# A change to a kernel

A Trainium2 kernel in Tile for eight cores. Each change is traced through the code before it is run; then its result is given, and at the end why.

## The inputs

From the reference program:

~~~python
kernel_name = 'mk_adj_resnorm_d2_adj_r2_9dc927'
~~~

The reference program's inputs, by name, type and shape, before any split over the cores:

~~~text
x: bfloat16 [4096, 128]
adj: bfloat16 [4096, 4096]
L0_gnn_gat_W: bfloat16 [3, 128, 128]
L0_gnn_gat_a: bfloat16 [3, 256, 1]
L0_gnn_edge_Wih: bfloat16 [384, 128]
L0_gnn_edge_Whh: bfloat16 [384, 128]
L0_gnn_edge_bih: bfloat16 [384]
L0_gnn_edge_bhh: bfloat16 [384]
L0_gnn_node_Wih: bfloat16 [384, 128]
L0_gnn_node_Whh: bfloat16 [384, 128]
L0_gnn_node_bih: bfloat16 [384]
L0_gnn_node_bhh: bfloat16 [384]
L1_gnn_W: bfloat16 [128, 128]
~~~

## The kernel

This version passes the check below. Parts that the changes do not touch are left out, as marked.

~~~python
from contextlib import ExitStack
import concourse.bass as bass
from concourse.expressions import RuntimeValue
from concourse import mybir
from concourse.masks import make_identity
BF = mybir.dt.bfloat16
F32 = mybir.dt.float32
ALU = mybir.AluOpType
AF = mybir.ActivationFunctionType
AX = mybir.AxisListType
PSUM = bass.MemoryType.PSUM
N, H, NH = 4096, 128, 3
RPC = N // 8
NT = RPC // 128
NJ = N // 128
KW = 32
HK = NH * KW
STEP = 64.0
SIG = 11.0
SHIFT = 34.74771391695638
FLOOR = 2.1e-14
TWO66 = float(2 ** 66)
EPS = 1e-5
SPAN = (KW - 1) * STEP + 56.0
MASKED = -9e15
# ... lines 26 to 68 left out
        t, _, k, v = cand[0]
# ... lines 70 to 106 left out
def input_shard_spec():
    return {}
def kernel(tc, ins, outs):
# ... lines 110 to 115 left out
    with ExitStack() as ctx:
        cst = ctx.enter_context(tc.tile_pool(name="cst", bufs=1))
        big = ctx.enter_context(tc.tile_pool(name="big", bufs=1))
        ps = ctx.enter_context(tc.tile_pool(name="ps", bufs=1, space=PSUM))
        ctx.enter_context(tc.manual_schedule())
        ph1 = ExitStack()
        natp = ph1.enter_context(tc.tile_pool(name="natp", bufs=1))
        def bank(b, nm, shape=(128, RPC), dt=F32):
            return ps.tile(list(shape), dt, tag=f"b{b}", name=nm)
        xb = [big.tile([128, 4, 128], BF, name=f"xb{r}") for r in range(8)]
        nat = [natp.tile([128, NT, 512], BF, name=f"nat{r}") for r in range(8)]
        def load_x(r, eng):
            blk = (pid + r) % 8
            eng.dma_start(out=xb[r][:], in_=x[bass.ds(blk * 512, 512), :].rearrange("(p t) h -> p t h", t=4))
        def load_adj(r, eng):
            blk = (pid + r) % 8
            return eng.dma_start(out=nat[r][:], in_=adj[bass.ds(pid * RPC, RPC), bass.ds(blk * 512, 512)].rearrange("(p t) c -> p t c", t=NT))
        rows = cst.tile([18, 128], BF, name="rows")
        gw = cst.tile([128, NH, 128], BF, name="gw")
        wn = cst.tile([128, 13, 128], BF, name="wn")
        epst = cst.tile([128, 1], F32, name="epst")
        scr = cst.tile([128, 1], F32, name="scr")
# ... lines 138 to 149 left out
        idb = cst.tile([128, 128], BF, name="idb")
        idf = cst.tile([128, 128], F32, name="idf")
        nid = cst.tile([128, 128], BF, name="nid")
        kst = cst.tile([128, KW], F32, name="kst")
        ckp = cst.tile([128, KW], F32, name="ckp")
        onesb = cst.tile([128, 1], BF, name="onesb")
# ... lines 156 to 162 left out
        Dm = cst.tile([HK, NH, KW], BF, name="Dm")
# ... lines 164 to 166 left out
        pk0 = cst.tile([HK, 1], F32, name="pk0")
        k31 = cst.tile([HK, 1], F32, name="k31")
        neg1 = cst.tile([HK, 1], F32, name="neg1")
# ... lines 170 to 173 left out
        sel6 = cst.tile([6, NH, 128], BF, name="sel6")
        for h in range(NH):
            nc.gpsimd.tensor_tensor(sel6[:, h, :], idb[0:6, h:h + 1].to_broadcast([6, 128]), idb[0:6, NH + h:NH + h + 1].to_broadcast([6, 128]), ALU.add)
        hmk = cst.tile([HK, NH], F32, name="hmk")
# ... lines 178 to 180 left out
        hmb = cst.tile([HK, NH], BF, name="hmb")
        nc.gpsimd.tensor_scalar(hmb[:], hmk[:], k31[:], None, ALU.mult)
        colp = bank(0, "colp", (128, 1024), BF)
        nc.tensor.transpose(colp[:, 0:6], rows[0:6, :], idb[0:6, 0:6])
        gwp = bank(2, "gwp", (128, 1024), BF)
        for h in range(NH):
            nc.tensor.transpose(gwp[:, h * 128:(h + 1) * 128], gw[:, h, :], idb[:])
        xtp = bank(1, "xtp", (128, 1024), BF)
        for t in range(4):
            nc.tensor.transpose(xtp[:, t * 128:(t + 1) * 128], xb[0][:, t, :], idb[:])
        acol = cst.tile([128, 6], BF, name="acol")
        nc.vector.tensor_copy(acol[:], colp[:, 0:6])
        gwT = cst.tile([128, NH, 128], BF, name="gwT")
        nc.vector.tensor_copy(gwT[:].rearrange("p a b -> p (a b)"), gwp[:, 0:384])
        xT = cst.tile([128, 512], BF, name="xT")
        nc.scalar.copy(xT[:], xtp[:, 0:512])
        wap = bank(3, "wap", (128, 6))
        for h in range(NH):
            nc.tensor.matmul(wap[:, 2 * h:2 * h + 2], lhsT=gwT[:, h, :], rhs=acol[:, 2 * h:2 * h + 2], start=True, stop=True)
        wab = cst.tile([128, 2, 6], BF, name="wab")
        nc.vector.tensor_copy(wab[:, 0, :], wap[:])
        nc.vector.tensor_tensor(wab[:, 1, :], wap[:], wab[:, 0, :], ALU.subtract)
        up = bank(4, "up", (128, NT, 12))
        for t in range(NT):
            nc.tensor.matmul(up[:, t, :], lhsT=xT[:, t * 128:(t + 1) * 128], rhs=wab[:].rearrange("p a b -> p (a b)"), start=True, stop=True)
        u32 = cst.tile([128, NT, 6], F32, name="u32")
        uo = cst.tile([128, NT, 2, 6], BF, name="uo")
        nc.vector.tensor_reduce(u32[:], up[:].rearrange("p t (a s) -> p t s a", a=2), AX.X, ALU.add)
        nc.vector.tensor_copy(uo[:, :, 0, :], u32[:])
        u_last = nc.vector.tensor_tensor(uo[:, :, 1, :], u32[:], uo[:, :, 0, :], ALU.subtract)
        ub_all = cst.tile([128, 16, NT * 12], BF, name="ub_all")
# ... lines 212 to 217 left out
        ub = cst.tile([128, NJ, 12], BF, name="ub")
        for r in range(4, 8):
            d = load_adj(r, nc.sync)
            if r == 4:
                tc.add_manual_dep(d.ins, u_last.ins.name, mybir.DependencyInfo(mybir.DependencyClass.Sync, mybir.DependencyReason.DATA), reason="keep the queue short until u is sent")
# ... lines 223 to 227 left out
        At = [big.tile([128, 2, RPC], BF, name=f"At{q}") for q in range(NJ // 2)]
        Pt = [natp.tile([128, 2, RPC], BF, name=f"Pt{q}") for q in range(NJ // 2)]
        mn = cst.tile([128, NJ // 2], F32, name="mn")
        def At_(jt):
            return At[jt // 2][:, jt % 2, :]
        def Pt_(jt):
            return Pt[jt // 2][:, jt % 2, :]
        dnm = cst.tile([128, NT, 128], F32, name="dnm")
        dn = cst.tile([128, NT], F32, name="dn")
        dnp1 = cst.tile([128, NT], F32, name="dnp1")
        dnh = cst.tile([128, NT], BF, name="dnh")
        pu = bank(5, "pu", (128, NT, 12))
        def gather_u(r):
            for jj in range(4):
                jt = 4 * r + jj
                for t in range(NT):
                    nc.tensor.matmul(pu[:, t, :], lhsT=Pt_(jt)[:, t * 128:(t + 1) * 128], rhs=ub[:, jt, :], start=(jt == 0 and t == 0), stop=(jt == NJ - 1), skip_group_check=True)
        nsp = bank(4, "nsp")
        def gather_x(j0, j1):
            for jt in range(j0, j1):
                nc.tensor.matmul(nsp[:], lhsT=xb[jt // 4][:, jt % 4, :], rhs=At_(jt), start=(jt == 0), stop=(jt == NJ - 1))
        rsp = bank(7, "rsp", (128, NT))
        def row_sums(j0, j1):
            for jt in range(j0, j1):
                for t in range(NT):
                    nc.tensor.matmul(rsp[:, t:t + 1], lhsT=At_(jt)[:, t * 128:(t + 1) * 128], rhs=onesb[:], start=(jt == 0 and t == 0), stop=(jt == NJ - 1), skip_group_check=True)
        for r in range(8):
            natv = nat[r][:].rearrange("p t (q s) -> p t s q", s=4)
            if r == 0:
                for t in range(NT):
                    sq = natv[:, t, t, :]
                    nc.vector.tensor_tensor(dnm[:, t, :], sq, idb[:], ALU.mult)
                    nc.vector.tensor_tensor(sq, sq, nid[:], ALU.mult)
            for s in range(2):
                q = 2 * r + s
                tp = bank(q % 4, f"atp{q}", (128, 2, 512), BF)
                for b in range(2):
                    for t in range(NT):
                        nc.tensor.transpose(tp[:, b, t * 128:(t + 1) * 128], natv[:, t, 2 * s + b, :], idb[:])
                nc.vector.tensor_scalar(At[q][:], tp[:], 1.0, None, ALU.mult, ALU.min, accum_out=mn[:, q:q + 1])
                if q % 2 == 0 or q % 4 == 1:
                    nc.scalar.activation(Pt[q][:], tp[:], AF.Sign)
                else:
                    nc.vector.tensor_scalar(Pt[q][:], At[q][:], 0.0, None, ALU.is_gt)
            if r == 1:
                nc.vector.tensor_copy(ub[:].rearrange("p j c -> p (j c)"), ub_all[:].rearrange("p a b -> p (a b)")[:, bass.ds(pid * (NT * 12), NJ * 12)])
            if r == 3:
                nc.vector.tensor_reduce(dn[:], dnm[:], AX.X, ALU.add)
                nc.vector.tensor_scalar(dnp1[:], dn[:], 1.0, None, ALU.add)
                nc.vector.tensor_copy(dnh[:], dn[:])
            if 2 <= r < 7:
                gather_u(r - 2)
                row_sums(4 * r - 8, 4 * r - 4)
            if r == 7:
                gather_u(5)
                gather_u(6)
            if 3 <= r < 7:
                gather_x(2 * r - 6, 2 * r - 4)
        gather_u(7)
        e_own = cst.tile([128, NT, 4], F32, name="e_own")
        etmp = cst.tile([128, NT, NH], F32, name="etmp")
        mn1 = cst.tile([128, 1], F32, name="mn1")
        nc.vector.tensor_reduce(mn1[:], mn[:], AX.X, ALU.min)
        nc.vector.tensor_scalar(e_own[:, :, 3:4].rearrange("p t c -> p (t c)"), mn1[:].to_broadcast([128, NT]), 0.0, -1e30, ALU.is_lt, ALU.mult)
        nc.vector.tensor_reduce(etmp[:], pu[:].rearrange("p t (a h s) -> p s t h a", a=2, s=2)[:, 0], AX.X, ALU.add)
        nc.vector.scalar_tensor_tensor(e_own[:, :, 0:NH], etmp[:], 0.2, etmp[:], ALU.mult, ALU.max)
        e_all = cst.tile([128, 16, NT * 4], F32, name="e_all")
# ... lines 295 to 300 left out
        wT = cst.tile([128, 13, 128], BF, name="wT")
        for k in range(4):
            tp = bank((6, 1, 3, 0)[k], f"wtp{k}", (128, 1024), BF)
            for g in range(3):
                nc.tensor.transpose(tp[:, g * 128:(g + 1) * 128], wn[:, 3 * k + g, :], idb[:])
            if k == 0:
                nc.tensor.transpose(tp[:, 384:512], wn[:, 12, :], idb[:])
            nc.vector.tensor_copy(wT[:, 3 * k:3 * k + 3, :].rearrange("f a b -> f (a b)").rearrange("f (p g) -> f g p", g=3), tp[:, 0:384].rearrange("f (g p) -> f g p", g=3))
            if k == 0:
                nc.scalar.copy(wT[:, 12, :], tp[:, 384:512])
        row_sums(20, NJ)
        rsum = cst.tile([128, NT], F32, name="rsum")
        gather_x(8, 10)
        mp = bank(2, "mp", (128, 1024), BF)
        nc.tensor.transpose(mp[:, 512:530], rows[:], idb[0:18, 0:18])
        for t in range(NT):
            nc.tensor.transpose(mp[:, t * 128:(t + 1) * 128], dnh[:, t:t + 1].to_broadcast([128, 128]), idb[:])
        bia = cst.tile([128, 12], F32, name="bia")
        nc.scalar.copy(bia[:], mp[:, 518:530])
        dnb = cst.tile([128, RPC], BF, name="dnb")
        nc.scalar.copy(dnb[:], mp[:, 0:512])
        brz = cst.tile([128, 2, 2], F32, name="brz")
        for g in range(2):
            nc.gpsimd.tensor_tensor(brz[:, g, :], bia[:, 6 * g:6 * g + 2], bia[:, 6 * g + 3:6 * g + 5], ALU.add)
        efl = e_all[:].rearrange("p a b -> p (a b)")
        em1 = cst.tile([128, NH], F32, name="em1")
        em2 = cst.tile([128, 1], F32, name="em2")
        emx = cst.tile([128, NH], F32, name="emx")
        nc.vector.tensor_tensor(rsum[:], rsp[:], dnp1[:], ALU.add)
        nc.vector.tensor_reduce(em1[:], efl[:, 0:128].rearrange("p (j h) -> p h j", h=4)[:, 0:NH], AX.X, ALU.max)
        nc.vector.tensor_reduce(em2[:], efl[:, 0:128], AX.X, ALU.min)
        emp = bank(0, "emp", (128, NH, 128))
        for h in range(NH):
            nc.tensor.transpose(emp[:, h, :], em1[:, h:h + 1].to_broadcast([128, 128]), idf[:])
        hnp = bank(1, "hnp")
        nc.tensor.matmul(hnp[:], lhsT=wT[:, 11, :], rhs=xT[:], start=True, stop=True)
        hep = bank(3, "hep")
        nc.tensor.matmul(hep[:], lhsT=wT[:, 5, :], rhs=xT[:], start=True, stop=True)
        emq = bank(5, "emq", (128, 128))
        nc.tensor.transpose(emq[:], em2[:].to_broadcast([128, 128]), idf[:])
        hn = cst.tile([128, RPC], BF, name="hn")
        he = cst.tile([128, RPC], BF, name="he")
        nc.scalar.activation(hn[:], hnp[:], AF.Identity, bias=bia[:, 11:12])
        nc.scalar.activation(he[:], hep[:], AF.Identity, bias=bia[:, 5:6])
        wgi = cst.tile([128, NH, 3, 128], BF, name="wgi")
        wgps = []
        for h in range(NH):
            wp = bank((2, 6, 7)[h], f"wgp{h}", (128, 384))
            nc.tensor.matmul(wp[:], lhsT=gwT[:, h, :], rhs=wT[:, 6:9, :].rearrange("p a b -> p (a b)"), start=True, stop=True)
            wgps.append(wp)
        nc.scalar.copy(wgi[:, 1].rearrange("p a b -> p (a b)"), wgps[1][:])
        gather_x(10, 18)
        dg = cst.tile([128, NT, 128], BF, name="dg")
        ej = cst.tile([128, NJ, 4], F32, name="ej")
        nc.vector.tensor_copy(ej[:].rearrange("p a b -> p (a b)"), efl[:, bass.ds(pid * (NT * 4), 8 * NT * 4)])
        nc.vector.tensor_reduce(emx[:], emp[:], AX.X, ALU.max)
        epj = ej[:, :, 0:NH]
        xe = cst.tile([128, NJ, NH], F32, name="xe")
        nc.vector.tensor_tensor(xe[:], epj, emx[:].unsqueeze(1).to_broadcast([128, NJ, NH]), ALU.subtract)
        sw = bank(6, "sw", (HK, RPC))
        wpool = ph1.enter_context(tc.tile_pool(name="wpool", bufs=4))
        wTy, args, wws, wtps = {}, {}, {}, {}
        CH = [(0, 2), (2, 4)] + [(4 * c, 4 * c + 4) for c in range(1, 8)]
        nC = len(CH)
        def w_arg(c):
            j0, j1 = CH[c]
            n = (j1 - j0) * NH
            arg = args[c] = wpool.tile([128, 4 * NH, KW], F32, tag="arg", name=f"arg{c}")
            xec = xe[:, j0:j1, :].rearrange("p j h -> p (j h)")
            nc.vector.tensor_tensor(arg[:, 0:n], xec.unsqueeze(2).to_broadcast([128, n, KW]), ckp[:].unsqueeze(1).to_broadcast([128, n, KW]), ALU.add)
            nc.vector.tensor_scalar(arg[:, 0:n], arg[:, 0:n], SHIFT, None, ALU.min)
        def w_exp(c):
            n = (CH[c][1] - CH[c][0]) * HK
            ww = wws[c] = wpool.tile([128, 4, HK], BF, tag="ww", name=f"ww{c}")
            nc.scalar.activation(ww[:].rearrange("p j k -> p (j k)")[:, 0:n], args[c][:].rearrange("p j k -> p (j k)")[:, 0:n], AF.Exp)
        def w_mm(c):
            j0, j1 = CH[c]
            yj = [jt for jt in range(j0, j1) if kinds[jt] == "Y"]
            if yj:
                wtps[c] = bank((3, 5)[c % 2], f"wyp{c}", (128, 1024), BF)
            for jt in range(j0, j1):
                nc.tensor.matmul(sw[:], lhsT=wws[c][:, jt - j0, :], rhs=Pt_(jt), start=(jt == 0), stop=(jt == NJ - 1))
            for k, jt in enumerate(yj):
                nc.tensor.transpose(wtps[c][0:HK, k * 128:(k + 1) * 128], wws[c][:, jt - j0, :], idb[:])
        def w_tab(c):
            j0, j1 = CH[c]
            yj = [jt for jt in range(j0, j1) if kinds[jt] == "Y"]
            if yj:
                wT4 = big.tile([HK, len(yj), 128], BF, name=f"wT4_{c}")
                nc.scalar.activation(wT4[:].rearrange("p a b -> p (a b)"), wtps[c][0:HK, 0:len(yj) * 128], AF.Copy, scale=1.0 / TWO66)
                for k, jt in enumerate(yj):
                    wTy[jt] = wT4[:, k, :]
        flg = cst.tile([128, 1], mybir.dt.int32, name="flg")
        def range_flag():
            lo = cst.tile([128, 1], F32, name="lo")
            hi = cst.tile([128, 1], F32, name="hi")
            nc.vector.tensor_reduce(hi[:], emx[:], AX.X, ALU.max)
            nc.vector.tensor_reduce(lo[:], emq[:], AX.X, ALU.min)
            nc.vector.tensor_scalar(flg[:], hi[:], lo[:], SPAN, ALU.subtract, ALU.is_gt)
        for c in range(nC + 2):
# ... lines 401 to 406 left out
            if c in (1, 2):
                nc.scalar.copy(wgi[:, 2 * (c - 1)].rearrange("p a b -> p (a b)"), wgps[2 * (c - 1)][:])
            if c >= 2:
                w_tab(c - 2)
        eb = cst.tile([128, NJ, NH], F32, name="eb")
        nc.vector.tensor_scalar(eb[:], xe[:], SIG, None, ALU.subtract)
        gather_x(18, 20)
        nsT = cst.tile([128, RPC], BF, name="nsT")
        ind = cst.tile([HK, RPC], BF, name="ind")
        nc.vector.tensor_scalar(ind[:], sw[:], FLOOR, None, ALU.is_le)
        nc.scalar.activation(scr[:], epst[:], AF.Sigmoid)
        kr = bank(5, "kr", (128, 2, NT, NH))
        for t in range(NT):
            nc.tensor.matmul(kr[:, 0, t, :], lhsT=ind[:, t * 128:(t + 1) * 128], rhs=hmb[:], start=True, stop=True)
        ohp = bank(7, "ohp", (HK, RPC))
        nc.tensor.matmul(ohp[:], lhsT=Dm[:].rearrange("p h k -> p (h k)"), rhs=ind[:], start=True, stop=True)
        krb = cst.tile([128, NT, NH], BF, name="krb")
        nc.vector.tensor_copy(krb[:], kr[:, 0])
        l01 = bank(0, "l01", (128, 2, RPC), BF)
        l2 = bank(1, "l2", (128, RPC), BF)
        lsb = [l01[:, 0, :], l01[:, 1, :], l2[:]]
        for h in range(NH):
            for t in range(NT):
                nc.tensor.transpose(lsb[h][:, t * 128:(t + 1) * 128], krb[:, t, h:h + 1].to_broadcast([128, 128]), idb[:])
        gather_x(20, 24)
        OH = cst.tile([HK, RPC], BF, name="OH")
        nc.vector.tensor_scalar(OH[:], ohp[:], pk0[:], None, ALU.add)
        S1 = cst.tile([HK, RPC], F32, name="S1")
        nc.vector.scalar_tensor_tensor(S1[:], sw[:], 1e-14, OH[:], ALU.max, ALU.mult)
        ph1.close()
        late = ctx.enter_context(tc.tile_pool(name="late", bufs=1))
        ph2 = ExitStack()
        wk = ph2.enter_context(tc.tile_pool(name="wk", bufs=1))
        flr = nc.alloc_registers("unsafe")
        def load_flag(*engines):
            for reg in flr.handles:
                if reg.engine in engines:
                    nc.reg_load(reg, flg[0:1, 0:1])
        load_flag(mybir.EngineType.Pool, mybir.EngineType.SP)
        srow = kr[:, 1]
        for t in range(NT):
            nc.tensor.matmul(srow[:, t, :], lhsT=S1[:, t * 128:(t + 1) * 128], rhs=hmk[:], start=True, stop=True)
        rS = cst.tile([128, NT, NH], F32, name="rS")
        rHL = cst.tile([128, NT, 6], BF, name="rHL")
        def inv_steps(n):
            if n == 0:
                nc.vector.tensor_scalar(rS[:], srow, NH / TWO66, None, ALU.mult)
            elif n == 1:
                nc.vector.reciprocal(rS[:], rS[:])
            elif n == 2:
                nc.vector.tensor_copy(rHL[:, :, 0:NH], rS[:])
            elif n == 3:
                nc.vector.tensor_tensor(rHL[:, :, NH:6], rS[:], rHL[:, :, 0:NH], ALU.subtract)
# ... lines 460 to 466 left out
        YB = (2, 6, 7)
        rSb = late.tile([128, NH, RPC], F32, name="rSb")
        def slot(cls, nm):
            i = cnt.get(cls, 0)
            cnt[cls] = i + 1
            return wk.tile([128, NH, RPC], BF, tag=f"{cls}{i % depth[cls]}", name=f"{cls}_{nm}")
        er = cst.tile([128, RPC], BF, name="er")
        ez = cst.tile([128, RPC], BF, name="ez")
        en = cst.tile([128, RPC], BF, name="en")
        ed = cst.tile([128, RPC], BF, name="ed")
        dE = cst.tile([128, RPC], BF, name="dE")
# ... lines 478 to 481 left out
        row6 = cst.tile([6, RPC], BF, name="row6")
        rows6 = {}
        def inv_rows():
            rows6["p"] = bank(YB[0], "rows6", (6, RPC), BF)
            for t in range(NT):
                nc.tensor.transpose(rows6["p"][:, t * 128:(t + 1) * 128], rHL[:, t, :], idb[:])
        def inv_rows_copy():
            nc.vector.tensor_copy(row6[:], rows6.pop("p")[:])
        def inv_bcast():
            rb = [bank(b, f"rb{h}") for h, b in enumerate((1, YB[2], YB[0]))]
            for h in range(NH):
                nc.tensor.matmul(rb[h][:], lhsT=sel6[:, h, :], rhs=row6[:], start=True, stop=True)
            for h in range(NH):
                nc.scalar.copy(rSb[:, h, :], rb[h][:])
        def edge_gates():
            pr, pz = bank(YB[0], "epr"), bank(YB[1], "epz")
            for k, pp in ((0, pr), (1, pz)):
                nc.tensor.matmul(pp[:], lhsT=wT[:, 3 + k, :], rhs=xT[:], start=True, stop=False)
                nc.tensor.matmul(pp[:], lhsT=wT[:, k, :], rhs=nsT[:], start=False, stop=True)
            pi = bank(0, "epi")
            nc.tensor.matmul(pi[:], lhsT=wT[:, 2, :], rhs=nsT[:], start=True, stop=False)
            nc.scalar.activation(er[:], pr[:], AF.Sigmoid, bias=brz[:, 0, 0:1])
            nc.scalar.activation(ez[:], pz[:], AF.Sigmoid, bias=brz[:, 0, 1:2])
            return pi
        nLt = sum(1 for k, _, _ in steps if k == "L")
        nYt = NH * nLt
        nY = 0
        bcast = False
        for kd, jt, h in steps:
            if kd == "E":
                if h == 0:
                    Es[jt] = slot("E" + kinds[jt], jt)
                nc.scalar.activation(Es[jt][:, h, :], lsb[h], AF.Sigmoid, bias=eb[:, jt, h:h + 1], scale=STEP)
                nE += 1
            elif kd == "L":
                if rows6:
                    inv_rows_copy()
                for hh in range(NH):
                    yps[jt, hh] = bank(YB[hh], f"y{jt}_{hh}")
                for hh in range(NH):
                    nc.tensor.matmul(yps[jt, hh][:], lhsT=wTy[jt][32 * hh:32 * hh + 32, :], rhs=OH[32 * hh:32 * hh + 32, :], start=True, stop=True)
                nL += 1
                if nL == 1:
                    gather_x(24, NJ)
                    nc.scalar.copy(nsT[:], nsp[:])
            elif kd == "Y":
                if h == 0:
                    Ts[jt] = slot("TY", jt)
                nc.vector.tensor_tensor(Ts[jt][:, h, :], yps[jt, h][:], At_(jt), ALU.mult)
            elif kd == "M":
                Ts[jt] = slot("T" + kinds[jt], jt)
                eng = nc.gpsimd if kinds[jt] == "P" else nc.vector
                eng.tensor_tensor(Ts[jt][:], Es[jt][:], At_(jt).unsqueeze(1).to_broadcast([128, NH, RPC]), ALU.mult)
            else:
                nc.tensor.matmul(na[h][:], lhsT=xb[jt // 4][:, jt % 4, :], rhs=Ts[jt][:, h, :], start=(nN[h] == 0), stop=(nN[h] == NJ - 1))
                nN[h] += 1
            nY += kd == "Y"
            if kd == "Y" or (kd == "M" and kinds[jt] == "S"):
                inv_steps(nDV)
                nDV += 1
                if nDV == 12:
                    load_flag(mybir.EngineType.PE, mybir.EngineType.DVE)
            if kd == "Y" and h == NH - 1 and nL == 3:
                inv_rows()
            elif rows6 and kd == "M" and kinds[jt] == "S":
                inv_rows_copy()
            if not bcast and nE == nEt and nY == nYt:
                inv_bcast()
                bcast = True
        nab = cst.tile([128, NH, RPC], BF, name="nab")
        epi = edge_gates()
        for t in range(NT):
            nc.gpsimd.tensor_scalar(dg[:, t, :], idb[:], dnp1[:, t:t + 1], None, ALU.mult)
        for h in range(NH):
            nc.vector.tensor_tensor(nab[:, h, :], na[h][:], rSb[:, h, :], ALU.mult)
        nc.vector.tensor_tensor(ed[:], he[:], er[:], ALU.mult)
        nc.tensor.matmul(epi[:], lhsT=idb[:], rhs=ed[:], start=False, stop=True)
        nc.scalar.activation(en[:], epi[:], AF.Tanh, bias=bia[:, 2:3])
        ph2.close()
        def exact():
            with tc.tile_pool(name="ex1", bufs=1) as sp:
                eS = sp.tile([128, NJ, 6], F32, name="eS")
                ubs = sp.tile([128, NJ, 6, 2], BF, name="ubs")
                ubv = ub[:].rearrange("p j (c s) -> p j c s", s=2)
                for s in range(2):
                    nc.vector.tensor_copy(ubs[:, :, :, s], ubv[:, :, :, 1 - s])
                with tc.tile_pool(name="ex2", bufs=1) as sq, tc.For_i(0, 8, 1) as i:
                    blk = (pid + i) % 8
                    full = sq.tile([128, 8, NT, 512], BF, name="full")
                    for r in range(8):
                        nc.sync.dma_start(out=full[:, r], in_=adj[bass.ds(blk * 512, 512), bass.ds(((pid + r) % 8) * 512, 512)].rearrange("(p t) c -> p t c", t=NT))
                    fv = full[:].rearrange("p r t (q s) -> p r t s q", s=4)
                    for t in range(NT):
                        sqr_ = fv[:, bass.ds(i, 1), t, t, :].rearrange("p a q -> p (a q)")
                        nc.vector.tensor_tensor(sqr_, sqr_, nid[:], ALU.mult)
                    pe = bank(5, "xpe", (128, NT, 12))
                    for jt in range(NJ):
                        tp = bank(jt % 2, f"xtp{jt}", (128, RPC), BF)
                        for t in range(NT):
                            nc.tensor.transpose(tp[:, t * 128:(t + 1) * 128], fv[:, jt // 4, t, jt % 4, :], idb[:])
                        pm = sq.tile([128, 2, RPC], BF, tag=f"pm{jt % 2}", name=f"pm{jt}")
                        nc.vector.tensor_scalar(pm[:, 0], tp[:], 0.0, None, ALU.is_gt)
                        nc.vector.tensor_scalar(pm[:, 1], tp[:], 0.0, None, ALU.is_lt)
                        for t in range(NT):
                            for m, uu in enumerate((ub[:, jt, :], ubs[:, jt].rearrange("p c s -> p (c s)"))):
                                nc.tensor.matmul(pe[:, t, :], lhsT=pm[:, m, t * 128:(t + 1) * 128], rhs=uu, start=(jt == 0 and t == 0 and m == 0), stop=(jt == NJ - 1 and m == 1), skip_group_check=True)
                    et = sq.tile([128, NT, 6], F32, name="et")
                    nc.vector.tensor_reduce(et[:], pe[:].rearrange("p t (a s) -> p t s a", a=2), AX.X, ALU.add)
                    nc.vector.scalar_tensor_tensor(eS[:, bass.ds(i * NT, NT), :], et[:], 0.2, et[:], ALU.mult, ALU.max)
                for h in range(NH):
                    with tc.tile_pool(name=f"ex3_{h}", bufs=1) as sq:
                        EB = [sq.tile([128, NJ, 128], F32, name=f"EB{h}_{s}") for s in range(2)]
                        for s in range(2):
                            for c in range(8):
                                bp = bank(c % 2, f"xbp{h}_{s}_{c}", (128, 4, 128))
                                for k in range(4):
                                    nc.tensor.transpose(bp[:, k, :], eS[:, 4 * c + k, 2 * h + s:2 * h + s + 1].to_broadcast([128, 128]), idf[:])
                                nc.vector.tensor_copy(EB[s][:, 4 * c:4 * c + 4, :], bp[:])
                        for t in range(NT):
                            Ar = sq.tile([128, 8, 512], BF, tag="Ar", name=f"Ar{h}_{t}")
                            for r in range(8):
# ... lines 603 to 606 left out
                            V = sq.tile([128, NJ, 128], F32, tag="V", name=f"V{h}_{t}")
                            for r in range(8):
                                js = slice(4 * r, 4 * r + 4)
                                V2 = sq.tile([128, 4, 128], F32, tag="V2", name=f"V2{h}_{t}_{r}")
                                nc.vector.scalar_tensor_tensor(V[:, js], av[:, r], 0.0, EB[0][:, js], ALU.is_gt, ALU.mult)
                                nc.vector.scalar_tensor_tensor(V2[:], av[:, r], 0.0, EB[1][:, js], ALU.is_lt, ALU.mult)
                                nc.vector.tensor_tensor(V[:, js], V[:, js], V2[:], ALU.add)
                                nc.vector.tensor_scalar(V2[:], av[:, r], 0.0, MASKED, ALU.is_equal, ALU.mult)
                                nc.vector.tensor_tensor(V[:, js], V[:, js], V2[:], ALU.add)
                            mx = sq.tile([128, 1], F32, tag="mx", name=f"mx{h}_{t}")
                            sm = sq.tile([128, 1], F32, tag="sm", name=f"sm{h}_{t}")
                            Vf = V[:].rearrange("p a b -> p (a b)")
                            nc.vector.tensor_reduce(mx[:], Vf, AX.X, ALU.max, negate=True)
                            nc.scalar.activation(Vf, Vf, AF.Exp, bias=mx[:], accum_out=sm[:])
                            nc.vector.tensor_scalar(sm[:], sm[:], float(NH), None, ALU.mult)
                            nc.vector.reciprocal(sm[:], sm[:])
                            nm = sq.tile([128, NJ, 128], BF, tag="nm", name=f"nm{h}_{t}")
                            for r in range(8):
                                js = slice(4 * r, 4 * r + 4)
                                nc.vector.scalar_tensor_tensor(nm[:, js], V[:, js], sm[:], av[:, r], ALU.mult, ALU.mult)
                            ac = bank(5, f"xac{h}_{t}", (128, 128))
                            for c in range(8):
                                tp = bank(c % 2, f"xtq{h}_{t}_{c}", (128, 4, 128), BF)
                                for k in range(4):
                                    nc.tensor.transpose(tp[:, k, :], nm[:, 4 * c + k, :], idb[:])
                                nt_ = sq.tile([128, 4, 128], BF, tag=f"nt{c % 2}", name=f"nt{h}_{t}_{c}")
                                nc.vector.tensor_copy(nt_[:], tp[:])
                                for k in range(4):
                                    nc.tensor.matmul(ac[:], lhsT=xb[c][:, k, :], rhs=nt_[:, k, :], start=(c == 0 and k == 0), stop=(c == 7 and k == 3))
                            nc.vector.tensor_copy(nab[:, h, t * 128:(t + 1) * 128], ac[:])
        def finish_layers(tl):
            pr, pi, pz = bank(YB[2], "npr"), bank(1, "npi"), bank(3, "npz")
            nc.tensor.matmul(pr[:], lhsT=wT[:, 9, :], rhs=xT[:], start=True, stop=False)
            nc.tensor.matmul(pz[:], lhsT=wT[:, 10, :], rhs=xT[:], start=True, stop=False)
            for h in range(NH):
                nc.tensor.matmul(pr[:], lhsT=wgi[:, h, 0, :], rhs=nab[:, h, :], start=False, stop=(h == NH - 1))
                nc.tensor.matmul(pz[:], lhsT=wgi[:, h, 1, :], rhs=nab[:, h, :], start=False, stop=(h == NH - 1))
                nc.tensor.matmul(pi[:], lhsT=wgi[:, h, 2, :], rhs=nab[:, h, :], start=(h == 0), stop=False)
            nr = tl.tile([128, RPC], BF, name="nr")
            nz = tl.tile([128, RPC], BF, name="nz")
            nn = tl.tile([128, RPC], BF, name="nn")
            nd = tl.tile([128, RPC], BF, name="nd")
            A1 = tl.tile([128, RPC], BF, name="A1")
            B1 = tl.tile([128, RPC], BF, name="B1")
            T1 = tl.tile([128, RPC], BF, name="T1")
            sqr = tl.tile([128, NT], F32, name="sqr")
            dis = tl.tile([128, NT], F32, name="dis")
            nc.scalar.activation(nr[:], pr[:], AF.Sigmoid, bias=brz[:, 1, 0:1])
            nc.scalar.activation(nz[:], pz[:], AF.Sigmoid, bias=brz[:, 1, 1:2])
            nc.vector.tensor_tensor(dE[:], xT[:], en[:], ALU.subtract)
            nc.vector.tensor_tensor(dE[:], dE[:], ez[:], ALU.mult)
            nc.vector.tensor_tensor(dE[:], dE[:], en[:], ALU.add)
            nc.vector.tensor_tensor(nd[:], nr[:], hn[:], ALU.mult)
            nc.tensor.matmul(pi[:], lhsT=idb[:], rhs=nd[:], start=False, stop=True)
            nc.scalar.activation(nn[:], pi[:], AF.Tanh, bias=bia[:, 8:9])
            nc.vector.tensor_tensor(dE[:], dE[:], dnb[:], ALU.mult)
            nc.vector.tensor_tensor(nz[:], nz[:], dnb[:], ALU.mult)
# ... lines 664 to 666 left out
            def vp(t):
                return vps[t // 2][:, t % 2, :]
            parts = [xT, dE, A1, T1]
            def vpart(m, t):
                nc.tensor.matmul(vp(t), lhsT=parts[m][:, t * 128:(t + 1) * 128], rhs=idb[:], start=(m == 0 and t % 2 == 0), stop=(m == 3), skip_group_check=True)
            for m in range(2):
                for t in range(NT):
# ... lines 674 to 677 left out
            for t in range(NT):
                vpart(3, t)
            nc.scalar.sqrt(sqr[:], rsum[:])
            nc.vector.reciprocal(dis[:], sqr[:])
            def stats(v, ts, nm):
                st = tl.tile([128, NT, 6], F32, name="st" + nm)
                mv = tl.tile([128, NT, 2], F32, name="mv" + nm)
                for t in ts:
                    nc.vector.bn_stats(st[:, t, :], v(t))
                for t in ts:
                    nc.vector.bn_aggr(mv[:, t, :], st[:, t, :])
                return mv
            mv = stats(vp, range(NT), "a")
            rinv = tl.tile([128, NT], F32, name="rinv")
            rs = tl.tile([128, NT], F32, name="rs")
            rsd = tl.tile([128, NT], F32, name="rsd")
            nbi = tl.tile([128, NT], F32, name="nbi")
            rsx = tl.tile([128, NT], F32, name="rsx")
            d2 = tl.tile([128, NT], F32, name="d2")
            nc.scalar.activation(rs[:].unsqueeze(2), mv[:, :, 1:2], AF.Sqrt, bias=epst[:])
            nc.vector.reciprocal(rs[:], rs[:])
            nc.vector.tensor_tensor(rsd[:], rs[:], dis[:], ALU.mult)
            nc.vector.scalar_tensor_tensor(nbi[:].unsqueeze(2), mv[:, :, 0:1], -1.0, rsd[:].unsqueeze(2), ALU.mult, ALU.mult)
            y = [tl.tile([128, 2, 128], BF, name=f"y_{f}") for f in range(2)]
            xd = tl.tile([128, NT, 128], F32, name="xd")
            def y_dve(t):
                nc.vector.tensor_scalar(y[t // 2][:, t % 2, :], vp(t), mv[:, t, 0:1], rsd[:, t:t + 1], ALU.subtract, ALU.mult)
            def y_act(t):
                nc.scalar.activation(y[t // 2][:, t % 2, :], vp(t), AF.Identity, bias=nbi[:, t:t + 1], scale=rsd[:, t:t + 1])
            y_dve(0)
            y_act(2)
            y_dve(1)
            y_act(3)
            yall = [tl.tile([128, 8, 256], BF, name=f"yall{f}") for f in range(2)]
# ... lines 712 to 719 left out
            oall = [tl.tile([128, 8, 128], BF, name=f"oall{t}") for t in range(NT)]
            osb = [tl.tile([128, 128], BF, name=f"o{t}") for t in range(NT)]
            u = tl.tile([128, NT, 128], F32, name="u")
            zb = tl.tile([128, RPC], BF, name="zb")
            rs2 = tl.tile([128, NT], F32, name="rs2")
            vs = tl.tile([128, NT], F32, name="vs")
            outv = out[:, :].rearrange("(r p t) f -> p r t f", r=8, t=NT)
            wrm = bank(3, "wrm")
            zps = [bank((1, YB[2], 0, YB[0])[t], f"zp{t}", (128, 128)) for t in range(NT)]
            ops = {}
            def l1_own(t):
                cols = slice(128 * t, 128 * t + 128)
                nc.tensor.matmul(zps[t][:], lhsT=y[t // 2][:, t % 2, :], rhs=dg[:, t, :], start=True, stop=False)
                for jt in range(4):
                    nc.tensor.matmul(zps[t][:], lhsT=y[jt // 2][:, jt % 2, :], rhs=At_(jt)[:, cols], start=False, stop=False)
            def l1_rest(t, gs):
                cols = slice(128 * t, 128 * t + 128)
                for g in gs:
                    yfl = yall[g][:].rearrange("p a b -> p (a b)")
                    for r in range(1, 8):
                        blk = (pid + r) % 8
                        for k in range(2):
                            jt = 4 * r + 2 * g + k
                            nc.tensor.matmul(zps[t][:], lhsT=yfl[:, bass.ds(blk * 256 + k * 128, 128)], rhs=At_(jt)[:, cols], start=False, stop=(jt == NJ - 1))
            def l1_lin(t):
                ops[t] = bank((YB[1], 3, 4, 5)[t], f"op{t}", (128, 128))
                nc.tensor.matmul(ops[t][:], lhsT=zb[:, t * 128:(t + 1) * 128], rhs=wT[:, 12, :], start=True, stop=True)
            def l1_norm(t):
                st = tl.tile([128, 6], F32, name=f"stb{t}")
                mv2 = tl.tile([128, 2], F32, name=f"mvb{t}")
                c = slice(t, t + 1)
                nc.vector.scalar_tensor_tensor(u[:, t, :], ops[t][:], 0.0, xd[:, t, :], ALU.max, ALU.add)
                nc.vector.bn_stats(st[:], u[:, t, :])
                nc.vector.bn_aggr(mv2[:], st[:])
                nc.scalar.activation(rs2[:, c], mv2[:, 1:2], AF.Sqrt, bias=epst[:], scale=d2[:, c])
                nc.vector.reciprocal(rs2[:, c], rs2[:, c])
                nc.vector.tensor_tensor(rs2[:, c], rs2[:, c], dis[:, c], ALU.mult)
                nc.vector.tensor_scalar(osb[t][:], u[:, t, :], mv2[:, 0:1], rs2[:, c], ALU.subtract, ALU.mult)
            for k in range(4):
                nc.tensor.matmul(wrm[:], lhsT=idb[:], rhs=At_(k), start=True, stop=True)
            for t in range(NT):
                l1_own(t)
            for k in range(4):
                nc.tensor.matmul(wrm[:], lhsT=idb[:], rhs=At_(k), start=True, stop=True)
            for t in range(NT):
                l1_rest(t, (0,))
                if t > 0:
                    l1_lin(t - 1)
                l1_rest(t, (1,))
                nc.scalar.copy(zb[:, t * 128:(t + 1) * 128], zps[t][:])
                if t > 0:
                    l1_norm(t - 1)
# ... lines 772 to 781 left out
        with tc.If(unsafe > 0, preferred_fallthrough_block=False) as cmp:
            exact()
            with tc.tile_pool(name="tlx", bufs=1) as tl:
                finish_layers(tl)
        with cmp.Else():
            with tc.tile_pool(name="tln", bufs=1) as tl:
                finish_layers(tl)
~~~

## The check

Each version is built for the chip and then run in the instruction-level simulator with its race detector on. The run must end, and the outputs must be finite and agree with the reference within bounds. A version can fail by a data race, a semaphore race, a deadlock, NaN or inf, wrong values, a read of memory that it has not written, or a refusal by the build. The simulator fills memory that was never written with NaN and refuses most reads of bytes that still belong to an earlier tile. Tile gives a tile its slot at its first write; tiles of one tag take their slots in the order in which the code first writes them, while other ready work may be reordered; a deadlock over slots is found when the kernel is built.

## Change 1, to the kernel above

~~~diff
--- before.py
+++ after.py
@@ -246,11 +246,8 @@
         def gather_x(j0, j1):
             for jt in range(j0, j1):
                 nc.tensor.matmul(nsp[:], lhsT=xb[jt // 4][:, jt % 4, :], rhs=At_(jt), start=(jt == 0), stop=(jt == NJ - 1))
-        rsp = bank(7, "rsp", (128, NT))
-        def row_sums(j0, j1):
-            for jt in range(j0, j1):
-                for t in range(NT):
-                    nc.tensor.matmul(rsp[:, t:t + 1], lhsT=At_(jt)[:, t * 128:(t + 1) * 128], rhs=onesb[:], start=(jt == 0 and t == 0), stop=(jt == NJ - 1), skip_group_check=True)
+        racc = natp.tile([128, NT, 512], F32, name="racc")
+        rsum = cst.tile([128, NT], F32, name="rsum")
         for r in range(8):
             natv = nat[r][:].rearrange("p t (q s) -> p t s q", s=4)
             if r == 0:
@@ -258,6 +255,8 @@
                     sq = natv[:, t, t, :]
                     nc.vector.tensor_tensor(dnm[:, t, :], sq, idb[:], ALU.mult)
                     nc.vector.tensor_tensor(sq, sq, nid[:], ALU.mult)
+            if r > 0:
+                nc.gpsimd.tensor_tensor(racc[:], nat[0][:] if r == 1 else racc[:], nat[r][:], ALU.add)
             for s in range(2):
                 q = 2 * r + s
                 tp = bank(q % 4, f"atp{q}", (128, 2, 512), BF)
@@ -277,7 +276,6 @@
                 nc.vector.tensor_copy(dnh[:], dn[:])
             if 2 <= r < 7:
                 gather_u(r - 2)
-                row_sums(4 * r - 8, 4 * r - 4)
             if r == 7:
                 gather_u(5)
                 gather_u(6)
@@ -308,9 +306,7 @@
             nc.vector.tensor_copy(wT[:, 3 * k:3 * k + 3, :].rearrange("f a b -> f (a b)").rearrange("f (p g) -> f g p", g=3), tp[:, 0:384].rearrange("f (g p) -> f g p", g=3))
             if k == 0:
                 nc.scalar.copy(wT[:, 12, :], tp[:, 384:512])
-        row_sums(20, NJ)
-        rsum = cst.tile([128, NT], F32, name="rsum")
-        gather_x(8, 10)
+        gather_x(8, 14)
         mp = bank(2, "mp", (128, 1024), BF)
         nc.tensor.transpose(mp[:, 512:530], rows[:], idb[0:18, 0:18])
         for t in range(NT):
@@ -326,7 +322,6 @@
         em1 = cst.tile([128, NH], F32, name="em1")
         em2 = cst.tile([128, 1], F32, name="em2")
         emx = cst.tile([128, NH], F32, name="emx")
-        nc.vector.tensor_tensor(rsum[:], rsp[:], dnp1[:], ALU.add)
         nc.vector.tensor_reduce(em1[:], efl[:, 0:128].rearrange("p (j h) -> p h j", h=4)[:, 0:NH], AX.X, ALU.max)
         nc.vector.tensor_reduce(em2[:], efl[:, 0:128], AX.X, ALU.min)
         emp = bank(0, "emp", (128, NH, 128))
@@ -349,7 +344,7 @@
             nc.tensor.matmul(wp[:], lhsT=gwT[:, h, :], rhs=wT[:, 6:9, :].rearrange("p a b -> p (a b)"), start=True, stop=True)
             wgps.append(wp)
         nc.scalar.copy(wgi[:, 1].rearrange("p a b -> p (a b)"), wgps[1][:])
-        gather_x(10, 18)
+        gather_x(14, 22)
         dg = cst.tile([128, NT, 128], BF, name="dg")
         ej = cst.tile([128, NJ, 4], F32, name="ej")
         nc.vector.tensor_copy(ej[:].rearrange("p a b -> p (a b)"), efl[:, bass.ds(pid * (NT * 4), 8 * NT * 4)])
@@ -410,7 +405,9 @@
                 w_tab(c - 2)
         eb = cst.tile([128, NJ, NH], F32, name="eb")
         nc.vector.tensor_scalar(eb[:], xe[:], SIG, None, ALU.subtract)
-        gather_x(18, 20)
+        gather_x(22, 24)
+        nc.vector.tensor_reduce(rsum[:], racc[:], AX.X, ALU.add)
+        nc.vector.tensor_tensor(rsum[:], rsum[:], dnp1[:], ALU.add)
         nsT = cst.tile([128, RPC], BF, name="nsT")
         ind = cst.tile([HK, RPC], BF, name="ind")
         nc.vector.tensor_scalar(ind[:], sw[:], FLOOR, None, ALU.is_le)
@@ -428,7 +425,7 @@
         for h in range(NH):
             for t in range(NT):
                 nc.tensor.transpose(lsb[h][:, t * 128:(t + 1) * 128], krb[:, t, h:h + 1].to_broadcast([128, 128]), idb[:])
-        gather_x(20, 24)
+        gather_x(24, 28)
         OH = cst.tile([HK, RPC], BF, name="OH")
         nc.vector.tensor_scalar(OH[:], ohp[:], pk0[:], None, ALU.add)
         S1 = cst.tile([HK, RPC], F32, name="S1")
@@ -522,7 +519,7 @@
                     nc.tensor.matmul(yps[jt, hh][:], lhsT=wTy[jt][32 * hh:32 * hh + 32, :], rhs=OH[32 * hh:32 * hh + 32, :], start=True, stop=True)
                 nL += 1
                 if nL == 1:
-                    gather_x(24, NJ)
+                    gather_x(28, NJ)
                     nc.scalar.copy(nsT[:], nsp[:])
             elif kd == "Y":
                 if h == 0:
@@ -555,8 +552,6 @@
         for h in range(NH):
             nc.vector.tensor_tensor(nab[:, h, :], na[h][:], rSb[:, h, :], ALU.mult)
         nc.vector.tensor_tensor(ed[:], he[:], er[:], ALU.mult)
-        nc.tensor.matmul(epi[:], lhsT=idb[:], rhs=ed[:], start=False, stop=True)
-        nc.scalar.activation(en[:], epi[:], AF.Tanh, bias=bia[:, 2:3])
         ph2.close()
         def exact():
             with tc.tile_pool(name="ex1", bufs=1) as sp:
@@ -576,7 +571,7 @@
                         nc.vector.tensor_tensor(sqr_, sqr_, nid[:], ALU.mult)
                     pe = bank(5, "xpe", (128, NT, 12))
                     for jt in range(NJ):
-                        tp = bank(jt % 2, f"xtp{jt}", (128, RPC), BF)
+                        tp = bank((1, 3)[jt % 2], f"xtp{jt}", (128, RPC), BF)
                         for t in range(NT):
                             nc.tensor.transpose(tp[:, t * 128:(t + 1) * 128], fv[:, jt // 4, t, jt % 4, :], idb[:])
                         pm = sq.tile([128, 2, RPC], BF, tag=f"pm{jt % 2}", name=f"pm{jt}")
@@ -593,7 +588,7 @@
                         EB = [sq.tile([128, NJ, 128], F32, name=f"EB{h}_{s}") for s in range(2)]
                         for s in range(2):
                             for c in range(8):
-                                bp = bank(c % 2, f"xbp{h}_{s}_{c}", (128, 4, 128))
+                                bp = bank((1, 3)[c % 2], f"xbp{h}_{s}_{c}", (128, 4, 128))
                                 for k in range(4):
                                     nc.tensor.transpose(bp[:, k, :], eS[:, 4 * c + k, 2 * h + s:2 * h + s + 1].to_broadcast([128, 128]), idf[:])
                                 nc.vector.tensor_copy(EB[s][:, 4 * c:4 * c + 4, :], bp[:])
@@ -626,7 +621,7 @@
                                 nc.vector.scalar_tensor_tensor(nm[:, js], V[:, js], sm[:], av[:, r], ALU.mult, ALU.mult)
                             ac = bank(5, f"xac{h}_{t}", (128, 128))
                             for c in range(8):
-                                tp = bank(c % 2, f"xtq{h}_{t}_{c}", (128, 4, 128), BF)
+                                tp = bank((1, 3)[c % 2], f"xtq{h}_{t}_{c}", (128, 4, 128), BF)
                                 for k in range(4):
                                     nc.tensor.transpose(tp[:, k, :], nm[:, 4 * c + k, :], idb[:])
                                 nt_ = sq.tile([128, 4, 128], BF, tag=f"nt{c % 2}", name=f"nt{h}_{t}_{c}")
@@ -642,6 +637,8 @@
                 nc.tensor.matmul(pr[:], lhsT=wgi[:, h, 0, :], rhs=nab[:, h, :], start=False, stop=(h == NH - 1))
                 nc.tensor.matmul(pz[:], lhsT=wgi[:, h, 1, :], rhs=nab[:, h, :], start=False, stop=(h == NH - 1))
                 nc.tensor.matmul(pi[:], lhsT=wgi[:, h, 2, :], rhs=nab[:, h, :], start=(h == 0), stop=False)
+            nc.tensor.matmul(epi[:], lhsT=idb[:], rhs=ed[:], start=False, stop=True)
+            nc.scalar.activation(en[:], epi[:], AF.Tanh, bias=bia[:, 2:3])
             nr = tl.tile([128, RPC], BF, name="nr")
             nz = tl.tile([128, RPC], BF, name="nz")
             nn = tl.tile([128, RPC], BF, name="nn")
@@ -725,7 +722,7 @@
             vs = tl.tile([128, NT], F32, name="vs")
             outv = out[:, :].rearrange("(r p t) f -> p r t f", r=8, t=NT)
             wrm = bank(3, "wrm")
-            zps = [bank((1, YB[2], 0, YB[0])[t], f"zp{t}", (128, 128)) for t in range(NT)]
+            zps = [bank((1, YB[2], YB[1], YB[0])[t], f"zp{t}", (128, 128)) for t in range(NT)]
             ops = {}
             def l1_own(t):
                 cols = slice(128 * t, 128 * t + 128)
@@ -742,7 +739,7 @@
                             jt = 4 * r + 2 * g + k
                             nc.tensor.matmul(zps[t][:], lhsT=yfl[:, bass.ds(blk * 256 + k * 128, 128)], rhs=At_(jt)[:, cols], start=False, stop=(jt == NJ - 1))
             def l1_lin(t):
-                ops[t] = bank((YB[1], 3, 4, 5)[t], f"op{t}", (128, 128))
+                ops[t] = bank((3, 4, 5, 1)[t], f"op{t}", (128, 128))
                 nc.tensor.matmul(ops[t][:], lhsT=zb[:, t * 128:(t + 1) * 128], rhs=wT[:, 12, :], start=True, stop=True)
             def l1_norm(t):
                 st = tl.tile([128, 6], F32, name=f"stb{t}")
~~~

### Trace

1. Hunks in order.
 - `rsp` (bank 7) and `row_sums` go; `racc` [128,4,512] F32 enters `natp`, and the `rsum` allocation moves up.
 - For r = 1..7 a GpSimd add accumulates `nat[r]` into `racc`.
 - The `row_sums` calls go; the `gather_x` ranges become 8-14, 14-22, 22-24, 24-28, 28-32.
 - `rsum` now comes from a reduce of `racc`, then `+ dnp1`.
 - The closing matmul of `epi` (bank 0) and its Tanh into `en` move into `finish_layers`.
 - `exact` uses banks 1 and 3 instead of 0 and 1.
 - `zps[2]` goes from bank 0 to bank 6; `ops` goes from (6,3,4,5) to (3,4,5,1).

2. Does `racc` hold the sums that `rsp` held? `load_adj` views rows as `(p t) c -> p t c`, so `nat[r][p,t,:]` is row 4p+t over 512 columns. The transposes put row p of tile t at column t*128+p of `At`, so `rsp[p,t]` summed that same row. Eight blocks of 512 give 4096 columns. At r = 1 the inputs are `nat[0]` and `nat[1]`; at r = 4 `racc` and `nat[4]`; at r = 7 `racc` and `nat[7]`. Each block enters once.

3. Is the diagonal counted twice? `nc.vector.tensor_tensor(sq, sq, nid[:], ALU.mult)` clears it in `nat[0]` at r = 0, and the GpSimd read comes at r = 1 in program order. Tile records that read after write and places the wait across the engines. `dnp1` then adds the diagonal plus one, as before.

4. Operands on GpSimd: `nat` and `racc` are SBUF tiles and no PSUM tile is named, so the rule against GpSimd touching PSUM is kept. The inputs are bf16, or F32 with bf16, and the output is F32. Elementwise work there is computed in fp32, and the sum stays in F32, so no low-precision accumulation arises. In-place `racc` keeps each element on its own partition, so the Trainium skill's GPSIMD warning about consecutive Pool instructions on different cores is not met: core k rereads only its own 16 partitions.

5. First write of `racc`: the r = 1 add writes all 4x512 without reading it. The reduce over X gives [128,4] into `rsum`, then `dnp1`, written at r == 3, is added. Both come before `ph1.close()`, so `natp` bytes reused by `late` or `wk` are covered by tracked accesses. The only later printed reader, `nc.scalar.sqrt(sqr[:], rsum[:])`, follows.

6. Space: `racc` takes 8 KiB per partition, beside 32 KiB of `nat` and 32 KiB of `Pt`. `big` has 8 KiB of `xb`, 32 KiB of `At` and the small `wT4` tiles. `wpool` takes 4 x (1536 + 768) = 9 KiB. The printed `cst` tiles are some tens of KiB. About 208 KiB is usable, so the first phase has wide room; the second phase no longer holds `natp`.

7. Could the new Pool adds make a cycle? They wait for the loads and for the r = 0 Vector write. The loads for r = 4..7 depend on `u_last`, which precedes the loop and needs no racc add. The reduce on Vector waits for the r = 7 add, which needs nothing from Vector after r = 0. Later Pool work such as `brz` only queues behind. No loop closes among the printed lines.

8. `gather_x`: the loop covers 0-2, 2-4, 4-6, 6-8; then 8-14, 14-22, 22-24, 24-28, 28-32. All 32 jt appear once and in order, with start at 0 and stop at 31. After the loop every `At` is written, so earlier reads are ordered. `nsp` keeps bank 4 up to `nc.scalar.copy(nsT[:], nsp[:])`, at the same place.

9. Bank 7 loses `rsp`. Its next tile `wgp2` simply has one owner less to wait for; `ohp` follows after the copy of `wgps[2]`.

10. `epi` now lives across the `If`. Does a tile of bank 0 first get written while `epi` still has readers ahead? Both branches call `finish_layers`, so the If branch must not take bank 0 or its tile would wait on an accessor in the Else branch. The printed users were `exact` (`jt % 2`, `c % 2`) and `zps[2]`; all are moved off. `pr`, `pi`, `pz`, `wrm` use 7, 1, 3, 3. The banks of `vps` stand in the omitted 664-666 and cannot be settled here; no printed line puts them in bank 0.

11. The accumulation of `epi`: `start=True` with `wT[:, 2, :]`, then a matmul with `start=False` in the branch taken. The Trainium skill's PSUM page says that `first_mm` clears a whole bank on the written quadrants. Matmuls between them (`pr`, `pz`, `pi`, and `exact`'s transposes in 1, 3 and 5) are in other banks, so the bits of bank 0 survive. Only one branch runs, so `ed` is added once. `ed` and `he` are in `cst`, outlast `ph2.close()`, and `ed` is written before the branch.

12. Is `en` written before its read? The Tanh stands before `nc.vector.tensor_tensor(dE[:], xT[:], en[:], ALU.subtract)` inside the same function. Yes, in both branches. The trace meets a second `stop=True` for `epi` in the Else; whether a builder check objects is not shown.

13. `exact` on bank 3: `tp` and `bp` alternate 1 and 3, each consumed by a Vector read before the next owner. Earlier tiles of bank 1 (`rb0`) end with the copy to `rSb`. `pe` and `ac` stay in 5, separate from both. Afterwards `pi` takes 1 and `pz` takes 3, with earlier owners read out.

14. `zps[2]` in bank 6: the earlier `epz` ends with the `ez` Sigmoid before the branch. `ops[0]` in bank 3 first writes at t = 1, after the last `wrm` matmul. `ops[1]` and `ops[2]` in 4 and 5 come after `xd`, which `l1_norm` needs anyway. `ops[3]` in bank 1 follows `zps[0]`, read by the `zb` copy at t = 0; its call is in the omitted 772-781, where only t = 3 is left. Four live `zps` in 1, 7, 6, 2 do not overlap `ops` in 3, 4, 5.

15. Weighing: sums, diagonal, ranges and bank owners all close on printed lines. The riskiest new access is the `epi` matmul inside both branches; it is closed by moving `exact` to `(1, 3)` and `zps[2]` to `YB[1]`, which leave bank 0 without a later printed owner. What remains open is the hidden `vps` banks, where bank 0 would deadlock, and a possible group check. The forecast is a pass.

Verdict before the run: it passes the check (chance of passing: 73 in 100).

### Result

The version passed the check.

## Why change 1 passed

A near version deadlocked:

~~~text
concourse.bass_interp.DeadlockException: Deadlock detected!
Tile zp2_4232 (needed by I-4248, InstMatmult from kernel.py::729) is waiting for a slot of tag 'b0' of pool 'ps' (bufs=1); all of that tag's slots are held by epi_1273.
If the tiles on a line above must be live at the same time, raise bufs= for their tag or give some of them another tag.
Core 0, ins I-4249, InstMatmult from kernel.py::731 deadlocked waiting for instruction I-4248, InstMatmult from kernel.py::729 to start in instruction I-4249
Core 0, ins I-4250, InstMatmult from kernel.py::731 deadlocked waiting for instruction I-4249, InstMatmult from kernel.py::731 to start in instruction I-4250
[cut]
~~~

From that version to this one:

~~~diff
--- before.py
+++ after.py
@@ -723,5 +723,5 @@
             outv = out[:, :].rearrange("(r p t) f -> p r t f", r=8, t=NT)
             wrm = bank(3, "wrm")
-            zps = [bank((1, YB[2], 0, YB[0])[t], f"zp{t}", (128, 128)) for t in range(NT)]
+            zps = [bank((1, YB[2], YB[1], YB[0])[t], f"zp{t}", (128, 128)) for t in range(NT)]
             ops = {}
             def l1_own(t):
@@ -740,5 +740,5 @@
                             nc.tensor.matmul(zps[t][:], lhsT=yfl[:, bass.ds(blk * 256 + k * 128, 128)], rhs=At_(jt)[:, cols], start=False, stop=(jt == NJ - 1))
             def l1_lin(t):
-                ops[t] = bank((YB[1], 3, 4, 5)[t], f"op{t}", (128, 128))
+                ops[t] = bank((3, 4, 5, 1)[t], f"op{t}", (128, 128))
                 nc.tensor.matmul(ops[t][:], lhsT=zb[:, t * 128:(t + 1) * 128], rhs=wT[:, 12, :], start=True, stop=True)
             def l1_norm(t):
~~~

The place likeliest to break was PSUM bank 0, which has one slot (`bufs=1`, tag `b0`). The change leaves `epi` open across the `If`: its last matmul and the Tanh into `en` now stand in `finish_layers`, which both arms call.

In the near version `zps[2]` still asked for bank 0. It stopped with "Tile zp2_4232 ... is waiting for a slot of tag 'b0' ... all of that tag's slots are held by epi_1273", and the following matmuls waited behind it. Likely, the slot could not be released because the other arm still holds accesses to `epi`; the message names the holder and the waiter, not the release that is missing.

The line that prevents this is `zps = [bank((1, YB[2], YB[1], YB[0])[t], ...`. It puts `zp2` in bank 6, whose `epz` is read into `ez` before the branch. `ops[t] = bank((3, 4, 5, 1)[t], ...` then leaves bank 6 alone, and `ops[3]` takes bank 1 from `zp0`. `exact` likewise moved to `(1, 3)`.

Before the change the Tanh read `epi` ahead of the branch, so bank 0 was free for `zp2`. The rule, one slot per tag held until its accessors are done, comes from the code and the message.

On a chip. No chip run of this version is shown, and a pass in the simulator leaves that open.

The trace in hindsight. Step 10 decided it: `epi` lives across the `If`, and no printed later tile takes bank 0.

Step 14 names the banks of `ops` rightly, but its reason, "come after `xd`, which `l1_norm` needs anyway", is not shown by the printed lines: `l1_lin` issues before `l1_norm` and reads only `zb` and `wT`, so for `ops[1]` that order could come only from an earlier owner of bank 4 in the left-out lines.

Step 11 slips in "`exact`'s transposes in 1, 3 and 5": the transposes are in 1 and 3, and bank 5 holds the matmuls into `pe` and `ac`. Its conclusion stands, since none of these is in bank 0.

Steps 10 and 14 lean on left-out lines (the `vps` banks, the last `l1_lin` call). The pass settles the open doubts: `vps` does not deadlock on bank 0, and the second `stop=True` for `epi` is accepted by the builder.

To carry over. When a change leaves a PSUM tile open across an `If` and finishes it in both arms, check that no tile first written inside either arm asks for that tile's one-slot bank.
